# A change to a kernel

A Trainium2 kernel in raw Bass. Each change is traced through the code before it is run; then its result is given, and at the end why.

## The inputs

From the reference program:

~~~python
kernel_name = 'mk_seq_preln_d2_jaxref_r8_e67c14'
~~~

The reference program's inputs, by name, type and shape:

~~~text
L0_attn_tokens: float32 [8, 256, 128]
L0_attn_Wq: float32 [128, 256]
L0_attn_Wkv: float32 [128, 1280]
L0_attn_Wout: float32 [1024, 128]
L0_ffn_w_gate: int32 [384, 128]
L0_ffn_w_up: int32 [384, 128]
L0_ffn_w_down: int32 [128, 384]
L1_attn_W: float32 [128]
L1_attn_U: float32 [128]
L1_attn_time_mix_k: float32 [1, 1, 128]
L1_attn_time_mix_v: float32 [1, 1, 128]
L1_attn_time_mix_r: float32 [1, 1, 128]
L1_attn_Wk: float32 [128, 128]
L1_attn_Wv: float32 [128, 128]
L1_attn_Wr: float32 [128, 128]
L1_attn_Wo: float32 [128, 128]
L1_ffn_router_w: float32 [128, 8]
L1_ffn_router_b: float32 [8]
L1_ffn_w1: float32 [8, 128, 512]
L1_ffn_b1: float32 [8, 512]
L1_ffn_w2: float32 [8, 512, 128]
L1_ffn_b2: float32 [8, 128]
~~~

## The kernel

This version passes the check below. Parts that the changes do not touch are left out, as marked.

~~~python
from contextlib import ExitStack
import concourse.bass as bass
from concourse import mybir
F32 = mybir.dt.float32
BF16 = mybir.dt.bfloat16
I32 = mybir.dt.int32
U32 = mybir.dt.uint32
ALU = mybir.AluOpType
ACT = mybir.ActivationFunctionType
AX = mybir.AxisListType
P = 128
BATCH, T = 8, 256
TOKENS = BATCH * T
TILES = TOKENS // P
# ... lines 15 to 25 left out
    def count(self, per, k=0):
        n = self.c * per + k
        return max(n, 0) if isinstance(self.i, int) else self.i * (2 * per) + n
    def half(self, per, k=0):
        return self.i * per + (self.c // 2 * per + k)
class Chain:
    def __init__(self, eng, sem, base=0):
        self.eng, self.sem, self.base, self.n = eng, sem, base, 0
    def done(self, ins):
        ins.then_inc(self.sem, 1)
        self.n += 1
        return self
# ... lines 38 to 55 left out
def attention_phase(nc, x_in, Wq, Wkv, Wout, ident_in, pick_in, sel_in, halves_in, x_res, sem_of, load_next, prepare_next, ahead, wkv):
    with ExitStack() as ctx:
        def sb(name, shape, dt=F32):
            return ctx.enter_context(nc.sbuf_tensor("at_" + name, shape, dt))
        def bank(name, shape=(P, 512)):
            return ctx.enter_context(nc.psum_tensor("at_" + name, list(shape), F32))
        sem = sem_of("at")
# ... lines 63 to 66 left out
        ident = sb("ident", [P, P])
# ... lines 68 to 74 left out
        rstd = sb("rstd", [P, TILES])
# ... lines 76 to 100 left out
        xt, g_bank, u_bank, y_bank = (sim[j // 2][:, j % 2, :] for j in range(4))
# ... lines 102 to 116 left out
        out_done, x1_ready = sem("out_done"), sem("x1_ready")
# ... lines 118 to 123 left out
        LAST = BATCH - 1
# ... lines 125 to 151 left out
            def project_v(b, j, bank):
                t, half = j // 2, j % 2
                mm(bank[:, :], xnT[b % 2][:, t * P:(t + 1) * P], w_v[:, half * 512:(half + 1) * 512],
                   start=True, stop=True).then_inc(v_done, 1)
# ... lines 156 to 468 left out
        def _(dve):
# ... lines 470 to 554 left out
            def first_statistics(c):
                dve.wait_ge(x1_ready, 2 * c + 2)
                ahead.statistics(link, ahead.of_ffn, c * TPC, c)
                link.done(ahead.averages(link, ahead.of_ffn, c * TPC, (c + 1) * TPC))
# ... lines 559 to 600 left out
            ahead.hidden(dve, 1, 1, u_bank)
            scale_ob(last, 0, of_end[0])
            scale_ob(last, 1, of_end[1])
            ahead.hidden(dve, 1, 2, u_bank)
            scale_ob(last, 2, of_end[2])
            scale_ob(last, 3, of_end[3])
            ahead.add_ffn(dve, 1, y_bank)
            dve.wait_ge(ahead.xf_added, 2)
            ahead.statistics(link, ahead.of_mix, 2 * TPC, 1)
# ... lines 610 to 616 stand in the diff
            link = Chain(pool, pool_chain)
            for dst, src in ((halves[:, :], halves_in), (pick[:, :, :], pick_in), (sel_f32[:, :, :], sel_in)):
                pool.dma_start(dst, src).then_inc(picks_loaded, 16)
            g.memset(f_parts[:, :, :], 0.0).then_inc(consts_ready, 1)
            pool.wait_ge(ident_loaded, 16)
            g.tensor_copy(ident16[:, :], ident[:, :]).then_inc(consts_ready, 1)
# ... lines 623 to 684 left out
CHUNKS = 4
TPC = TILES // CHUNKS
CW = TPC * P
HIDDEN = 384
HB = HIDDEN // P
INT_SCALE = 1.0 / 127.0
class FfnInputs:
    def __init__(self, ctx, nc):
        self.w_int = ctx.enter_context(nc.sbuf_tensor("ff_w_int", [P, 3, HIDDEN], I32))
        self.w_gu = ctx.enter_context(nc.sbuf_tensor("ff_w_gu", [P, 2, HIDDEN], F32))
        self.w_dn = ctx.enter_context(nc.sbuf_tensor("ff_w_dn", [P, HB, P], F32))
        self.ident = ctx.enter_context(nc.sbuf_tensor("ff_ident", [P, P], F32))
# ... lines 697 to 710 left out
class WkvInputs:
    def __init__(self, ctx, nc):
        def sb(name, shape):
            return ctx.enter_context(nc.sbuf_tensor("wk_" + name, shape, F32))
        self.w = {m: sb("w_" + m, [P, P]) for m in ("k", "v", "r", "o")}
        self.w_old = {m: sb("w_old_" + m, [P, P]) for m in MIX}
        self.ident, self.minus = sb("ident", [P, P]), sb("minus", [P, P])
        self.cols, self.keep = sb("cols", [P, 5]), sb("keep", [P, 3])
        self.minus_u = sb("minus_u", [P, 1])
# ... lines 720 to 738 left out
EXPERTS, EXPERT_HIDDEN, CAPACITY = 8, 512, 320
# ... lines 740 to 744 left out
ROW = P + 2 * EXPERTS
FAR = 1e6
def moe_consts(np):
    tokens = np.arange(TILES, dtype=np.float32) * P + np.arange(P, dtype=np.float32)[:, None]
    return {
        "iota": np.tile(np.arange(EXPERTS, dtype=np.float32), (P, 1)),
# ... lines 751 to 755 left out
        def sb(name, shape):
            return ctx.enter_context(nc.sbuf_tensor("mo_" + name, shape, F32))
        self.ident, self.tri32 = sb("ident", [P, P]), sb("tri32", [P, P])
        self.iota, self.tokens = sb("iota", [P, EXPERTS]), sb("tokens", [P, TILES])
        self.rw, self.rb = sb("rw", [P, EXPERTS]), sb("rb", [P, EXPERTS])
# ... lines 761 to 764 left out
        self.slots = nc.dram_tensor("mo_slots", [SLOTS, ROW], F32).ap()
# ... lines 766 to 771 left out
        for dst, src in ((self.ident[:, :], a["c_ident"]), (self.rw[:, :], a["router_w"]), (self.tri32[:, :], a["tri"]),
                         (self.iota[:, :], a["iota"]), (self.tokens[:, :], a["tokens"]),
                         (self.rb[:, :], a["router_b"].partition_broadcast(P)),
                         (self.b1_rows[:, :], a["b1"].rearrange("e (k p) -> (e k) p", p=P)),
                         (self.b2[:, :], a["b2"].rearrange("e d -> (e d)").partition_broadcast(P))):
# ... lines 777 to 799 left out
            "rstd": sb("rstd", [P, n]), "a": sb("a", [P, n]), "shift": sb("shift", [P, n])}
class Ahead:
    def __init__(self, ctx, nc, ffn, x_res):
        def sb(name, shape):
            return ctx.enter_context(nc.sbuf_tensor("ah_" + name, shape, F32))
        def sem(name):
            return ctx.enter_context(nc.semaphore("ah_" + name))
        self.nc, self.ffn, self.x_res = nc, ffn, x_res
        self.xf, self.xfT = sb("xf", [P, TPC, P]), [sb(f"xfT{i}", [P, CW]) for i in range(2)]
        self.silu, self.h = [sb(f"silu{i}", [P, CW]) for i in range(HB)], sb("h", [P, HB, CW])
        self.xw, self.xwT = sb("xw", [P, TPC, P]), [sb(f"xwT{i}", [P, CW // T, T + 1]) for i in range(2)]
        self.decay = sb("decay", [P, 2])
        self.of_ffn = normal_tiles(lambda n, s: sb("lf_" + n, s), TILES)
        self.of_mix = normal_tiles(lambda n, s: sb("lm_" + n, s), 10 * TPC)
        self.decay_ready, self.prepared = sem("decay_ready"), sem("prepared")
        self.ln_f_ready, self.xf_ready, self.tf_done, self.xfT_ready = (
            sem("ln_f_ready"), sem("xf_ready"), sem("tf_done"), sem("xfT_ready"))
        self.gate_done, self.silu_ready, self.up_done, self.h_ready = (
            sem("gate_done"), sem("silu_ready"), sem("up_done"), sem("h_ready"))
        self.down_done, self.xf_added = sem("down_done"), sem("xf_added")
        self.ln_ready, self.xw_ready, self.tw_done, self.xwT_ready, self.r_done = (
            sem("ln_ready"), sem("xw_ready"), sem("tw_done"), sem("xwT_ready"), sem("r_done"))
# ... lines 822 to 826 left out
    def transpose(self, src, xt, done):
        for a in range(TPC):
            last = self.nc.tensor.transpose(xt[:, a * P:(a + 1) * P], src(a), self.ffn.ident[:, :])
        last.then_inc(done, 1)
    def transpose_f(self, pe, c, xt):
        pe.wait_ge(self.xf_ready, c + 1)
        self.transpose(lambda a: self.xf[:, a, :], xt, self.tf_done)
    def transpose_w(self, pe, c, xt):
        pe.wait_ge(self.xw_ready, c + 1)
        self.transpose(lambda a: self.xw[:, a, :], xt, self.tw_done)
    def gate(self, pe, c, k, bank):
        pe.wait_ge(self.xfT_ready, c + 1)
        if HB * c + k:
            pe.wait_ge(self.silu_ready, HB * c + k)
        self.nc.tensor.matmul(bank, self.ffn.w_gu[:, 0, k * P:(k + 1) * P], self.xfT[c % 2][:, :], start=True,
                              stop=True).then_inc(self.gate_done, 1)
    def up(self, pe, c, k, bank):
        pe.wait_ge(self.xfT_ready, c + 1)
        if HB * c + k:
            pe.wait_ge(self.h_ready, HB * c + k)
        self.nc.tensor.matmul(bank, self.ffn.w_gu[:, 1, k * P:(k + 1) * P], self.xfT[c % 2][:, :], start=True,
                              stop=True).then_inc(self.up_done, 1)
# ... lines 849 to 863 left out
    def normalize_f(self, act, c):
        act.wait_ge(self.ln_f_ready, max(c, 1))
        if c:
            act.wait_ge(self.tf_done, c)
        self.normalize(lambda a: self.xf[:, a, :], c, self.of_ffn, c * TPC, self.xf_ready)
    def normalize_w(self, act, c):
        act.wait_ge(self.ln_ready, c + 1)
        if c:
            act.wait_ge(self.tw_done, c)
        self.normalize(lambda a: self.xw[:, a, :], c, self.of_mix, 2 * c * TPC, self.xw_ready)
    def copy_f(self, act, c, xt):
        act.wait_ge(self.tf_done, c + 1)
        if c > 1:
            act.wait_ge(self.up_done, HB * (c - 1))
        self.nc.scalar.copy(self.xfT[c % 2][:, :], xt).then_inc(self.xfT_ready, 1)
    def copy_w(self, act, c, xt):
        act.wait_ge(self.tw_done, c + 1)
        if c > 1:
            act.wait_ge(self.r_done, c - 1)
        self.nc.scalar.copy(self.xwT[c % 2][:, :, 1:T + 1], xt.rearrange("p (b t) -> p b t", t=T)).then_inc(self.xwT_ready, 1)
    def silu_of(self, act, c, k, bank):
        act.wait_ge(self.gate_done, HB * c + k + 1)
        if c:
            act.wait_ge(self.h_ready, HB * (c - 1) + k + 1)
        self.nc.scalar.activation(self.silu[k][:, :], bank, ACT.Silu).then_inc(self.silu_ready, 1)
    def hidden(self, dve, c, k, bank):
        dve.wait_ge(self.silu_ready, HB * c + k + 1)
        dve.wait_ge(self.up_done, HB * c + k + 1)
        if c:
            dve.wait_ge(self.down_done, c)
        self.nc.vector.tensor_tensor(self.h[:, k, :], self.silu[k][:, :], bank, ALU.mult).then_inc(self.h_ready, 1)
    def add(self, c, y, added):
        x = self.x_res[:, c * CW:(c + 1) * CW]
        self.nc.vector.tensor_tensor(x, x, y, ALU.add).then_inc(added, 1)
    def add_ffn(self, dve, c, bank):
        dve.wait_ge(self.down_done, c + 1)
        self.add(c, bank, self.xf_added)
    def statistics(self, link, t, at, c):
        for a in range(TPC):
            n = c * TPC + a
            link.done(self.nc.vector.bn_stats(t["stats"][:, at + a, :], self.x_res[:, n * P:(n + 1) * P]))
    def averages(self, link, t, first, end):
        link.wait()
        for a in range(first, end):
            last = self.nc.vector.bn_aggr(t["mv"][:, a, :], t["stats"][:, a, :])
            if a < end - 1:
                link.done(last)
        return last
    def inverse_deviations(self, link, t, first, end, done):
        nc = self.nc
        var, rstd, a = (t[n][:, first:end] for n in ("var", "rstd", "a"))
        link.wait()
        link(nc.vector.tensor_scalar(var, t["mv"][:, first:end, 1], LN_EPS, None, ALU.add))
        rsqrt(nc, link, rstd, var, a, rstd.bitcast(I32), var.bitcast(I32))
        self.shifts(t, first, end, done)
    def shifts(self, t, first, end, done):
        self.nc.vector.scalar_tensor_tensor(t["shift"][:, first:end], t["mv"][:, first:end, 0], -1.0, t["rstd"][:, first:end],
                                            ALU.mult, ALU.mult).then_inc(done, 1)
class RouteState:
    def __init__(self, ctx, nc):
# ... lines 924 to 930 stand in the diff
        def sb(name, shape, dt=F32):
            return ctx.enter_context(nc.sbuf_tensor("mi_" + name, shape, dt))
        def bank(name):
            return ctx.enter_context(nc.psum_tensor("mi_" + name, [P, 512], F32))
        sem = sem_of("mi")
        NB = CW // T
        LAST = CHUNKS - 1
        seq = [P, NB, T]
        by_batch = lambda t: t[:, :].rearrange("p (b t) -> p b t", b=NB)
        flat = lambda t: t[:, :, :].rearrange("p b t -> p (b t)")
        full = lambda t: t[:, :, :]
        w, w_old, minus, cols, minus_u = wkv.w, wkv.w_old, wkv.minus, wkv.cols, wkv.minus_u
        decay, xwT = ahead.decay, ahead.xwT
# ... lines 944 to 946 left out
        e1b, e2b, e1, ev, inv_den, q, rw = (sb(n, seq) for n in ("e1b", "e2b", "e1", "ev", "inv_den", "q", "rw"))
        soft = sb("soft", [P, CW])
        pair = lambda n: sb(n, [P, 2, NB, T])
        here, past, total_of, scaled = pair("here"), pair("past"), pair("total"), pair("scaled")
        e2 = here[:, 1, :, :]
# ... lines 952 to 974 stand in the diff
        pp_ready, sums_ready, v_used, totals = sem("pp_ready"), sem("sums_ready"), sem("v_used"), sem("totals")
        u_ready, e_ready = sem("u_ready"), sem("e_ready")
        gate_part, log_gate, gated = sem("gate_part"), sem("log_gate"), sem("gated")
        log_ready, inv_ready, scaled_ready, rw_ready, out_done, xw_added = (
            sem("log_ready"), sem("inv_ready"), sem("scaled_ready"), sem("rw_ready"), sem("out_done"), sem("xw_added"))
# ... lines 980 to 991 stand in the diff
        @block.gpsimd
        def _(pool):
            g = nc.gpsimd
            g.memset(eps[:, :], LN_EPS).then_inc(consts, 1)
            g.memset(pp[:, :, 0:1], MIN_P).then_inc(consts, 1)
# ... lines 997 to 1028 stand in the diff
                return mm(by_batch(dst), w[m][:, :], xwT[c % 2][:, :, 1:T + 1], start=False, stop=True)
            def project_k(c):
                pe.wait_ge(wkv.prepared, 9)
                pe.wait_ge(ahead.prepared, 3)
                pe.wait_ge(xwT_ready, c + 1)
                if c:
                    pe.wait_ge(u_ready, 4 * c)
                project("k", c, d_bank).then_inc(k_done, 1)
            def subtract_max(c):
                pe.wait_ge(pp_ready, c + 1)
                mm(by_batch(d_bank), minus[:, :], pp[:, :, 0:T], start=False, stop=True, skip_group_check=True).then_inc(d_done, 1)
            def project_v(c):
                if c:
                    pe.wait_ge(v_used, c)
                project("v", c, v_bank).then_inc(v_done, 1)
            def project_r(c):
# ... lines 1045 to 1117 stand in the diff
                act.wait_ge(ahead.ln_ready, c + 3)
                ahead.normalize(lambda a: rows[:, c * TPC + a, 0:P], c, ln, (2 * c + 3) * TPC, xm_ready)
            def copy_m(c):
                act.wait_ge(tm_done, c + 1)
# ... lines 1122 to 1147 stand in the diff
                if c:
                    act.wait_ge(scaled_ready, c)
                nc.scalar.activation(full(inv_den), total_of[:, 1, :, :], ACT.Ln).then_inc(log_ready, 1)
                act.wait_ge(log_ready, c + 1)
                nc.scalar.activation(full(inv_den), full(inv_den), ACT.Exp, scale=-1.0).then_inc(inv_ready, 1)
            def gate(c):
# ... lines 1154 to 1158 left out
                nc.scalar.activation(soft[:, :], soft[:, :], ACT.Exp, scale=-1.0).then_inc(gate_part, 1)
                act.wait_ge(gate_part, 3 * c + 2)
                nc.scalar.activation(soft[:, :], soft[:, :], ACT.Ln, bias=1.0).then_inc(gate_part, 1)
# ... lines 1162 to 1225 stand in the diff
                ahead.shifts(ln, first, end, ahead.ln_ready)
            def running_max(c):
                dve.wait_ge(k_done, c + 1)
                if c:
                    dve.wait_ge(d_done, c)
                for b in range(NB):
                    done = v.tensor_tensor_scan(pp[:, b, 1:T + 1], decay[:, 1:2].to_broadcast([P, T]), by_batch(d_bank)[:, b, :],
                                                MIN_P, ALU.add, ALU.max)
# ... lines 1234 to 1236 left out
            def states(c):
# ... lines 1238 to 1240 left out
                for n, src in enumerate((ev, e2b)):
                    for b in range(NB):
                        done = v.tensor_tensor_scan(sums[:, n, b, 1:T + 1], e1b[:, b, :], src[:, b, :], 0.0, ALU.mult, ALU.add)
# ... lines 1244 to 1246 left out
            def total(c):
# ... lines 1248 to 1253 left out
            def gate(c):
                dve.wait_ge(gate_part, 3 * c + 3)
                stt(r_bank[:, :], r_bank[:, :], 0.0, soft[:, :], ALU.min, ALU.subtract).then_inc(log_gate, 1)
            def finish(c):
                dve.wait_ge(inv_ready, c + 1)
                dve.wait_ge(totals, c + 1)
                tt(scaled[:, :, :, :], total_of[:, :, :, :], inv_den[:, :, :].unsqueeze(1).to_broadcast([P, 2, NB, T]),
                   ALU.mult).then_inc(scaled_ready, 1)
                dve.wait_ge(scaled_ready, c + 1)
                link(stt(full(q), scaled[:, 1, :, :], -2.0, scaled[:, 0, :, :], ALU.add, ALU.mult))
                dve.wait_ge(gated, c + 1)
# ... lines 1265 to 1343 stand in the diff
            return ctx.enter_context(nc.sbuf_tensor("mo_" + name, shape, dt))
        def bank(name):
            return ctx.enter_context(nc.psum_tensor("mo_" + name, [P, 512], F32))
        sem = sem_of("mo")
        slots, answers, emptied, zeroed = inputs.slots, inputs.answers, inputs.emptied, inputs.zeroed
        SPP = SLOTS // P
        ident, b1_rows, b2, w1, w2 = inputs.ident, inputs.b1_rows, inputs.b2, inputs.w1, inputs.w2
        consts_loaded, w1_loaded, w2_loaded = inputs.consts_loaded, inputs.w1_loaded, inputs.w2_loaded
# ... lines 1352 to 1354 left out
        to, gate = sb("to", [P, EXPERTS * 3], U32), sb("gate", [P, EXPERTS * 3])
# ... lines 1356 to 1364 left out
        te_done, xeT_ready, up_done, gelu_ready, down_done = (
            sem("te_done"), sem("xeT_ready"), sem("up_done"), sem("gelu_ready"), sem("down_done"))
# ... lines 1367 to 1418 left out
            def up(e):
                pe.wait_ge(w1_loaded[e.par], e.half(16, 16))
                for k in range(KB):
                    pe.wait_ge(gelu_ready, e.count(KB, k - KB + 1))
                    mm(h_bank[k][:, 0:CAPACITY], w1[e.par][:, k * P:(k + 1) * P], xeT[:, bass.ds(e.count(CAPACITY), CAPACITY)],
                       start=True, stop=True).then_inc(up_done, 1)
# ... lines 1425 to 1520 left out
    half = (np.arange(P) // DK) % 2
# ... lines 1522 to 1527 left out
        x_res = ctx.enter_context(nc.sbuf_tensor("x_res", [P, TILES * P], F32))
        moe = {n: a["L1_ffn_" + n] for n in ("router_w", "router_b", "w1", "b1", "w2", "b2")}
        moe.update(c_ident=a["ident"], iota=a["iota"], tri=a["tri"], tokens=a["tokens"])
        ffn_inputs, wkv_inputs = FfnInputs(ctx, nc), WkvInputs(ctx, nc)
        ahead = Ahead(ctx, nc, ffn_inputs, x_res)
# ... lines 1533 to 1544 left out
                        a["ident"], a["pick"], a["sel"], a["halves"], x_res, sem_of, load_ffn_and_wkv, prepare, ahead, wkv_inputs)
# ... lines 1546 to 1568 left out
~~~

## The check

Each version is built for the chip and then run in the instruction-level simulator with its race detector on. The run must end, and the outputs must be finite and agree with the reference within bounds. A version can fail by a data race, a semaphore race, a deadlock, NaN or inf, wrong values, a read of memory that it has not written, or a refusal by the build. The simulator fills memory that was never written with NaN and refuses most reads of bytes that still belong to an earlier tile. The race detector takes semaphore waits and drains, with what follows from them, as order. Queue order serves between TensorE's matmuls and transposes, except in the row-tile case below; on another engine it does not order a compute instruction's write after an earlier compute instruction's read, whatever the distance. It also counts as data races, when nothing orders them, two engines on one PSUM bank and 32-partition quadrant, reads included; two matmuls from different row tiles of one tiling mode into one bank and quadrant; and two Pool instructions in which different Q7 cores both read or both write the same 16 partitions, the cores being counted from each operand's start partition. A wait on an engine's compute instruction covers its earlier compute instructions. Most reads of SBUF or PSUM bytes last written under another tensor's name are refused, padding included.

## Change 1, to the kernel above

~~~diff
--- before.py
+++ after.py
@@ -610,7 +610,6 @@
             link.done(ahead.averages(link, ahead.of_mix, 2 * TPC, 3 * TPC))
             ahead.inverse_deviations(link, ahead.of_mix, 2 * TPC, 3 * TPC, ahead.ln_ready)
             residual(last, m1)
-            first_statistics(CHUNKS - 1)
         @block.gpsimd
         def _(pool):
             g = nc.gpsimd
@@ -924,7 +923,7 @@
         def sb(name, shape, dt=F32):
             return ctx.enter_context(nc.sbuf_tensor("ro_" + name, shape, dt))
         self.rows = sb("rows", [P, TILES, ROW])
-        self.put = [sb(f"put{k}", [P, TILES], U32) for k in range(2)]
+        self.put = sb("put", [P, 2, TILES], U32)
         self.scattered = ctx.enter_context(nc.semaphore("ro_scattered"))
 def mid_phase(nc, ahead, wkv, moe, state, x_res, sem_of, load_next):
     with ExitStack() as ctx:
@@ -952,23 +951,29 @@
         rows, put, scattered = state.rows, state.put, state.scattered
         iota, tokens, rwt, rb = moe.iota, moe.tokens, moe.rw, moe.rb
         tri, ones = sb("tri", [P, P], BF16), sb("ones", [P, P], BF16)
-        far_iota, slot_base = (sb(n, [P, EXPERTS]) for n in ("far_iota", "slot_base"))
+        low_iota, bound = (sb(n, [P, EXPERTS]) for n in ("low_iota", "bound"))
+        slot_base, one_row, centring, rwc = (
+            sb("slot_base", [P, EXPERTS]), sb("one_row", [1, P]), sb("centring", [P, P]), sb("rwc", [P, EXPERTS]))
         xmT = sb("xmT", [P, CW])
-        wide = lambda n, dt=F32: sb(n, [P, TPC, EXPERTS], dt)
-        logits, eq, cand, masked, prod, over, slot = (
-            wide(n) for n in ("logits", "eq", "cand", "masked", "prod", "over", "slot"))
-        hot = [wide(f"hot{k}") for k in range(2)]
+        WIDE = 2 * TPC
+        wide = lambda n: sb(n, [P, WIDE, EXPERTS])
+        logits, expd, eq, cand, masked, over, slot = (
+            wide(n) for n in ("logits", "expd", "eq", "cand", "masked", "over", "slot"))
+        hot, prod = (sb(n, [P, 2, WIDE, EXPERTS]) for n in ("hot", "prod"))
         mask = sb("mask", [P, TILES, EXPERTS], BF16)
-        top, denom, best, expert = (sb(n, [P, TPC]) for n in ("top", "denom", "best", "expert"))
+        top, denom, best, expert = (sb(n, [P, WIDE]) for n in ("top", "denom", "best", "expert"))
+        place_of = sb("place_of", [P, 2, WIDE])
         ln = ahead.of_mix
         seed, eps = sb("seed", [P, 10 * TPC]), sb("eps", [P, 1])
         xt, g_bank, u_bank, d_bank, v_bank, r_bank, yf_bank, yw_bank = (
             bank(n) for n in ("xt", "g", "u", "d", "v", "r", "yf", "yw"))
-        N = TPC * EXPERTS
-        def route_bank(m):
-            return v_bank if m == LAST else yw_bank
-        def out_bank(c):
-            return yf_bank if c == LAST else yw_bank
+        ROUTED = ((0, 2 * TPC), (2 * TPC, 3 * TPC), (3 * TPC, TILES))
+        def route_bank(r):
+            first, end = ROUTED[r]
+            bank_of = u_bank if r == len(ROUTED) - 1 else g_bank
+            return bank_of[:, 0:(end - first) * EXPERTS].rearrange("p (t e) -> p t e", e=EXPERTS)
+        def group_of(c):
+            return max(c - 1, 0)
         consts, xm_ready, tm_done, xmT_ready = sem("consts"), sem("xm_ready"), sem("tm_done"), sem("xmT_ready")
         xf_added, xfT_ready, xwT_ready, r_done = ahead.xf_added, ahead.xfT_ready, ahead.xwT_ready, ahead.r_done
         k_done, v_done, d_done = sem("k_done"), sem("v_done"), sem("d_done")
@@ -980,12 +985,13 @@
         var_ready, log_var, seed_ready = sem("var_ready"), sem("log_var"), sem("seed_ready")
         logits_done, shifted, exp_ready = sem("logits_done"), sem("shifted"), sem("exp_ready")
         mask_ready, counts_done, routed = sem("mask_ready"), sem("counts_done"), sem("routed")
+        centred, rwc_ready = sem("centred"), sem("rwc_ready")
         chain = sem("chain")
         block = ctx.enter_context(nc.Block())
         def formed(c):
             return 2 <= c < CHUNKS
         def norm_columns(c):
-            return (2 * c + 1) * TPC, (2 * c + (3 if formed(c + 1) else 2)) * TPC
+            return (2 * c + 3) * TPC, (2 * c + (5 if formed(c + 2) else 4)) * TPC
         @block.sync
         def _(sp):
             load_next(sp)
@@ -997,32 +1003,39 @@
             g.memset(sums[:, :, :, 0:1], 0.0).then_inc(consts, 1)
             moe.make_blanks(g)
             g.memset(ones[:, :], 1.0).then_inc(consts, 1)
+            g.memset(one_row[:, :], 1.0).then_inc(consts, 1)
             pool.wait_ge(moe.consts_loaded, 16 * 8)
+            g.tensor_scalar(centring[:, :], moe.ident[:, :], -1.0 / P, None, ALU.add).then_inc(consts, 1)
             g.tensor_copy(tri[:, :], moe.tri32[:, :]).then_inc(consts, 1)
-            g.tensor_scalar(far_iota[:, :], iota[:, :], float(EXPERTS), None, ALU.add).then_inc(consts, 1)
+            g.tensor_scalar(low_iota[:, :], iota[:, :], -float(EXPERTS), None, ALU.add).then_inc(consts, 1)
             g.tensor_scalar(slot_base[:, :], iota[:, :], float(CAPACITY), -1.0, ALU.mult, ALU.add).then_inc(consts, 1)
+            g.tensor_scalar(bound[:, :], iota[:, :], float(CAPACITY), CAPACITY - 1.0, ALU.mult, ALU.add).then_inc(consts, 1)
             pool.wait_ge(moe.emptied, 16)
-            for c in range(CHUNKS):
+            for r, (first, end) in enumerate(ROUTED):
+                pool.wait_ge(routed, r + 1)
+                pool.wait_ge(xm_ready, end // TPC)
                 for k in range(2):
-                    pool.wait_ge(routed, 2 * c + k + 1)
-                    for t in range(c * TPC, c * TPC + TPC):
-                        g.indirect_dma_start(moe.slots, bass.IndirectOffsetOnAxis(put[k][:, t:t + 1], 0), rows[:, t, :], None,
+                    for t in range(first, end):
+                        g.indirect_dma_start(moe.slots, bass.IndirectOffsetOnAxis(put[:, k, t:t + 1], 0), rows[:, t, :], None,
                                              bounds_check=SLOTS - 1, oob_is_err=False).then_inc(scattered, 16)
         @block.tensor
         def _(pe):
             mm = nc.tensor.matmul
             def transpose_m(c):
-                pe.wait_ge(xm_ready, c + 1)
-                pe.wait_ge(xfT_ready, CHUNKS)
-                pe.wait_ge(xwT_ready, min(c + 2, CHUNKS))
-                ahead.transpose(lambda a: rows[:, c * TPC + a, 0:P], xt, tm_done)
+                pe.wait_ge(xw_added, c + 1)
+                if c == 0:
+                    pe.wait_ge(xfT_ready, CHUNKS)
+                elif c < LAST:
+                    pe.wait_ge(xwT_ready, c + 2)
+                else:
+                    pe.wait_ge(xmT_ready, c)
+                ahead.transpose(lambda a: x_res[:, (c * TPC + a) * P:(c * TPC + a + 1) * P], xt, tm_done)
             def transpose_w(c):
                 if c > 1:
-                    pe.wait_ge(xfT_ready, CHUNKS)
                     pe.wait_ge(xmT_ready, c - 1)
                 ahead.transpose_w(pe, c, xt)
             def transpose_f(c):
-                pe.wait_ge(xwT_ready, c - 1)
+                pe.wait_ge(xwT_ready, 2)
                 ahead.transpose_f(pe, c, xt)
             def project(m, c, dst):
                 mm(by_batch(dst), w_old[m][:, :], xwT[c % 2][:, :, 0:T], start=True, stop=False)
@@ -1045,73 +1058,100 @@
                 if c:
                     pe.wait_ge(rw_ready, c)
                 project("r", c, r_bank).then_inc(r_done, 1)
+            def gate(c, k, bank):
+                pe.wait_ge(ahead.xfT_ready, c + 1)
+                pe.wait_ge(ahead.silu_ready, HB * c + max(k - 1, 0))
+                mm(bank[:, :], ahead.ffn.w_gu[:, 0, k * P:(k + 1) * P], ahead.xfT[c % 2][:, :], start=True,
+                   stop=True).then_inc(ahead.gate_done, 1)
+            def up(c, k, bank):
+                if bank is yf_bank and formed(c - 1):
+                    pe.wait_ge(xf_added, c)
+                pe.wait_ge(ahead.h_ready, HB * c + max(k - 1, 0))
+                mm(bank[:, :], ahead.ffn.w_gu[:, 1, k * P:(k + 1) * P], ahead.xfT[c % 2][:, :], start=True,
+                   stop=True).then_inc(ahead.up_done, 1)
             def output(c):
                 pe.wait_ge(rw_ready, c + 1)
-                if c == LAST:
-                    pe.wait_ge(xf_added, CHUNKS)
-                elif c:
-                    pe.wait_ge(routed, 2 * c)
+                if c:
+                    pe.wait_ge(xw_added, c)
+                else:
+                    pe.wait_ge(ahead.silu_ready, HB * CHUNKS)
                 for a in range(TPC):
-                    done = mm(out_bank(c)[:, a * P:(a + 1) * P], flat(rw)[:, a * P:(a + 1) * P], w["o"][:, :], start=True, stop=True)
+                    done = mm(yw_bank[:, a * P:(a + 1) * P], flat(rw)[:, a * P:(a + 1) * P], w["o"][:, :], start=True, stop=True)
                 done.then_inc(out_done, 1)
+            def centre():
+                pe.wait_ge(consts, 10)
+                pe.wait_ge(ahead.silu_ready, HB * CHUNKS)
+                mm(g_bank[:, 0:EXPERTS], centring[:, :], rwt[:, :], start=True, stop=True).then_inc(centred, 1)
             def logit(c):
-                pe.wait_ge(moe.consts_loaded, 16 * 8)
+                pe.wait_ge(rwc_ready, 1)
                 pe.wait_ge(xmT_ready, c + 1)
                 if c == LAST:
-                    pe.wait_ge(v_used, CHUNKS)
-                else:
-                    pe.wait_ge(xw_added, c + 1)
+                    pe.wait_ge(ahead.h_ready, HB * CHUNKS)
+                elif c > 1:
+                    pe.wait_ge(routed, group_of(c))
+                at = c * TPC - ROUTED[group_of(c)][0]
                 for a in range(TPC):
-                    last = mm(route_bank(c)[:, a * EXPERTS:(a + 1) * EXPERTS], xmT[:, a * P:(a + 1) * P], rwt[:, :], start=True, stop=True)
+                    last = mm(route_bank(group_of(c))[:, at + a, :], xmT[:, a * P:(a + 1) * P], rwc[:, :], start=True, stop=True)
                 last.then_inc(logits_done, 1)
-            def count(c):
-                pe.wait_ge(consts, 7)
-                pe.wait_ge(mask_ready, c + 1)
-                place = route_bank(c)[:, 0:N].rearrange("p (t e) -> p t e", e=EXPERTS)
-                last = mm(place, tri[:, :], mask[:, c * TPC:(c + 1) * TPC, :], start=True, stop=False)
-                for t in range((c + 1) * TPC - 1):
-                    first = max(t - c * TPC + 1, 0)
-                    width = [P, TPC - first, EXPERTS]
-                    last = mm(place[:, first:TPC, :], ones[:, :], mask[:, t:t + 1, :].to_broadcast(width),
-                              start=False, stop=t == (c + 1) * TPC - 2)
+            def count(r):
+                first, end = ROUTED[r]
+                n = end - first
+                pe.wait_ge(mask_ready, r + 1)
+                place = route_bank(r)
+                mm(place, one_row[0:1, :], slot_base[0:1, :].unsqueeze(1).to_broadcast([1, n, EXPERTS]), start=True, stop=False)
+                mm(place, tri[:, :], mask[:, first:end, :], start=False, stop=False)
+                for t in range(end - 1):
+                    at = max(t - first + 1, 0)
+                    last = mm(place[:, at:n, :], ones[:, :], mask[:, t:t + 1, :].to_broadcast([P, n - at, EXPERTS]),
+                              start=False, stop=t == end - 2)
                 last.then_inc(counts_done, 1)
-            def period(c):
-                hidden, ahead_of, behind = formed(c + 2), c < LAST, c > 0
-                if c <= LAST:
-                    subtract_max(c)
-                if hidden:
-                    ahead.up(pe, c + 2, 0, u_bank[:, :])
-                if c <= LAST:
-                    project_v(c)
-                if hidden:
-                    ahead.up(pe, c + 2, 1, u_bank[:, :])
-                if c <= LAST:
-                    project_r(c)
-                if behind:
-                    transpose_m(c - 1)
-                    logit(c - 1)
-                if hidden:
-                    ahead.up(pe, c + 2, 2, u_bank[:, :])
-                if ahead_of:
-                    transpose_w(c + 1)
-                    project_k(c + 1)
-                if c == LAST:
-                    output(c)
-                if hidden:
-                    ahead.down(pe, c + 2, yf_bank[:, :])
-                if formed(c + 3):
-                    transpose_f(c + 3)
-                    ahead.gate(pe, c + 3, 0, g_bank[:, :])
-                if behind:
-                    count(c - 1)
-                if c < LAST:
-                    output(c)
-                if formed(c + 3):
-                    ahead.gate(pe, c + 3, 1, g_bank[:, :])
-                    ahead.gate(pe, c + 3, 2, g_bank[:, :])
             project_k(0)
-            for c in range(CHUNKS + 1):
-                period(c)
+            subtract_max(0)
+            transpose_w(1)
+            project_v(0)
+            project_r(0)
+            up(2, 0, u_bank)
+            up(2, 1, yf_bank)
+            project_k(1)
+            transpose_f(3)
+            project_v(1)
+            up(2, 2, u_bank)
+            gate(3, 0, g_bank)
+            subtract_max(1)
+            gate(3, 1, yw_bank)
+            gate(3, 2, g_bank)
+            ahead.down(pe, 2, yf_bank[:, :])
+            output(0)
+            project_r(1)
+            up(3, 0, u_bank)
+            centre()
+            transpose_m(0)
+            logit(0)
+            up(3, 1, yf_bank)
+            transpose_w(2)
+            project_v(2)
+            project_k(2)
+            up(3, 2, u_bank)
+            subtract_max(2)
+            ahead.down(pe, 3, yf_bank[:, :])
+            output(1)
+            project_r(2)
+            transpose_m(1)
+            logit(1)
+            transpose_w(3)
+            project_v(3)
+            project_k(3)
+            output(2)
+            subtract_max(3)
+            count(0)
+            project_r(3)
+            transpose_m(2)
+            logit(2)
+            output(3)
+            count(1)
+            transpose_m(3)
+            logit(3)
+            count(2)
         @block.scalar
         def _(act):
             def normalize_m(c):
@@ -1122,26 +1162,26 @@
                 if c:
                     act.wait_ge(logits_done, c)
                 nc.scalar.copy(xmT[:, :], xt[:, :]).then_inc(xmT_ready, 1)
-            def weigh(c):
+            def weigh(c, half):
                 act.wait_ge(d_done, c + 1)
-                for half, exps in enumerate(((full(e1b), full(e2b)), (full(e1), e2))):
-                    below, above = ((decay[:, 0:1], decay[:, 1:2]), (cols[:, 1:2], minus_u[:, :]))[half]
-                    if c and half:
-                        act.wait_ge(totals, c)
-                    elif c:
-                        act.wait_ge(sums_ready, 2 * c)
-                    for n, (scale, bias) in enumerate(((1.0, below), (-1.0, above))):
-                        if c:
-                            act.wait_ge(e_ready, 4 * (c - 1) + 2 * half + n + 1)
-                        nc.scalar.activation(full(u[2 * half + n]), by_batch(d_bank), ACT.Relu, scale=scale, bias=bias).then_inc(u_ready, 1)
-                    for n, dst in enumerate(exps):
-                        act.wait_ge(u_ready, 4 * c + 2 * half + n + 1)
-                        nc.scalar.activation(dst, full(u[2 * half + n]), ACT.Exp, scale=-1.0).then_inc(e_ready, 1)
+                exps = ((full(e1b), full(e2b)), (full(e1), e2))[half]
+                below, above = ((decay[:, 0:1], decay[:, 1:2]), (cols[:, 1:2], minus_u[:, :]))[half]
+                if c and half:
+                    act.wait_ge(totals, c)
+                elif c:
+                    act.wait_ge(sums_ready, 2 * c)
+                for n, (scale, bias) in enumerate(((1.0, below), (-1.0, above))):
+                    if c:
+                        act.wait_ge(e_ready, 4 * (c - 1) + 2 * half + n + 1)
+                    nc.scalar.activation(full(u[2 * half + n]), by_batch(d_bank), ACT.Relu, scale=scale, bias=bias).then_inc(u_ready, 1)
+                for n, dst in enumerate(exps):
+                    act.wait_ge(u_ready, 4 * c + 2 * half + n + 1)
+                    nc.scalar.activation(dst, full(u[2 * half + n]), ACT.Exp, scale=-1.0).then_inc(e_ready, 1)
             def seeds(c):
                 first, end = norm_columns(c)
-                act.wait_ge(var_ready, c)
+                act.wait_ge(var_ready, c + 1)
                 nc.scalar.activation(ln["var"][:, first:end], ln["mv"][:, first:end, 1], ACT.Ln, bias=eps[:, :]).then_inc(log_var, 1)
-                act.wait_ge(log_var, c)
+                act.wait_ge(log_var, c + 1)
                 nc.scalar.activation(seed[:, first:end], ln["var"][:, first:end], ACT.Exp, scale=-0.5).then_inc(seed_ready, 1)
             def invert(c):
                 act.wait_ge(totals, c + 1)
@@ -1162,64 +1202,81 @@
             def open_gate(c):
                 act.wait_ge(log_gate, c + 1)
                 nc.scalar.activation(r_bank[:, :], r_bank[:, :], ACT.Exp).then_inc(gated, 1)
-            def exp_logits(c):
-                act.wait_ge(shifted, c + 1)
-                nc.scalar.activation(full(logits), full(logits), ACT.Exp).then_inc(exp_ready, 1)
-            def period(c):
-                behind, ahead_of = c > 0, c < LAST
-                if c == 0:
-                    ahead.normalize_w(act, 1)
-                if c <= LAST:
-                    weigh(c)
-                if behind:
-                    seeds(c)
-                if c <= LAST:
-                    gate(c)
-                if c == 0:
-                    ahead.copy_w(act, 1, xt[:, :])
-                if formed(c + 3):
-                    ahead.normalize_f(act, c + 3)
-                if behind:
-                    normalize_m(c - 1)
-                    copy_m(c - 1)
-                if c <= LAST:
-                    invert(c)
-                    open_gate(c)
-                if behind and ahead_of:
-                    ahead.normalize_w(act, c + 1)
-                    ahead.copy_w(act, c + 1, xt[:, :])
-                if formed(c + 3):
-                    ahead.copy_f(act, c + 3, xt[:, :])
-                if behind:
-                    exp_logits(c - 1)
-                if formed(c + 3):
-                    for k in range(HB):
-                        ahead.silu_of(act, c + 3, k, g_bank[:, :])
-                    nc.scalar.preload_act_table_set("natural_log_exp_and_others")
+            def exp_logits(r):
+                n = ROUTED[r][1] - ROUTED[r][0]
+                act.wait_ge(shifted, r + 1)
+                if r:
+                    act.wait_ge(routed, r)
+                nc.scalar.activation(expd[:, 0:n, :], logits[:, 0:n, :], ACT.Exp).then_inc(exp_ready, 1)
             nc.scalar.preload_act_table_set("natural_log_exp_and_others")
             act.wait_ge(consts, 3)
-            for c in range(CHUNKS + 1):
-                period(c)
+            ahead.normalize_w(act, 1)
+            weigh(0, 0)
+            ahead.copy_w(act, 1, xt[:, :])
+            weigh(0, 1)
+            gate(0)
+            ahead.normalize_f(act, 3)
+            invert(0)
+            open_gate(0)
+            ahead.copy_f(act, 3, xt[:, :])
+            for k, bank_of in enumerate((g_bank, yw_bank, g_bank)):
+                ahead.silu_of(act, 3, k, bank_of[:, :])
+            nc.scalar.preload_act_table_set("natural_log_exp_and_others")
+            weigh(1, 0)
+            weigh(1, 1)
+            act.wait_ge(centred, 1)
+            nc.scalar.copy(rwc[:, :], g_bank[:, 0:EXPERTS]).then_inc(rwc_ready, 1)
+            copy_m(0)
+            seeds(0)
+            gate(1)
+            ahead.normalize_w(act, 2)
+            ahead.copy_w(act, 2, xt[:, :])
+            invert(1)
+            open_gate(1)
+            normalize_m(0)
+            weigh(2, 0)
+            weigh(2, 1)
+            copy_m(1)
+            seeds(1)
+            gate(2)
+            ahead.normalize_w(act, 3)
+            ahead.copy_w(act, 3, xt[:, :])
+            invert(2)
+            open_gate(2)
+            exp_logits(0)
+            normalize_m(1)
+            weigh(3, 0)
+            weigh(3, 1)
+            copy_m(2)
+            seeds(2)
+            gate(3)
+            normalize_m(2)
+            invert(3)
+            open_gate(3)
+            exp_logits(1)
+            copy_m(3)
+            seeds(3)
+            normalize_m(3)
+            exp_logits(2)
         @block.vector
         def _(dve):
             v = nc.vector
             link = Chain(dve, chain)
             tt, stt = v.tensor_tensor, v.scalar_tensor_tensor
-            def add_hidden(c):
+            def add_ffn(c):
                 ahead.add_ffn(dve, c, yf_bank[:, :])
                 dve.wait_ge(xf_added, c + 1)
                 ahead.statistics(link, ln, 2 * c * TPC, c)
-            def variances(c):
-                m = c - 1
-                dve.wait_ge(out_done, m + 1)
-                ahead.add(m, out_bank(m)[:, :], xw_added)
-                dve.wait_ge(xw_added, m + 1)
-                ahead.statistics(link, ln, (2 * m + 3) * TPC, m)
+            def add_output(c):
+                dve.wait_ge(out_done, c + 1)
+                ahead.add(c, yw_bank[:, :], xw_added)
+                dve.wait_ge(xw_added, c + 1)
+                ahead.statistics(link, ln, (2 * c + 3) * TPC, c)
                 ahead.averages(link, ln, *norm_columns(c)).then_inc(var_ready, 1)
             def inverse_deviations(c):
                 first, end = norm_columns(c)
                 var, rstd, a, y = ln["mv"][:, first:end, 1], ln["rstd"][:, first:end], ln["a"][:, first:end], seed[:, first:end]
-                dve.wait_ge(seed_ready, c)
+                dve.wait_ge(seed_ready, c + 1)
                 link(stt(a, var, LN_EPS, y, ALU.add, ALU.mult))
                 link(stt(a, a, -0.5, y, ALU.mult, ALU.mult))
                 link(stt(rstd, a, 1.5, y, ALU.add, ALU.mult))
@@ -1265,79 +1322,111 @@
                 if c:
                     dve.wait_ge(out_done, c)
                 stt(full(rw), full(q), -1.0, by_batch(r_bank), ALU.mult, ALU.mult).then_inc(rw_ready, 1)
-            shape = [P, TPC, EXPERTS]
-            each = lambda t: t[:, :].unsqueeze(1).to_broadcast(shape)
-            every = lambda t: t.unsqueeze(2).to_broadcast(shape)
-            def shift(c):
-                dve.wait_ge(moe.consts_loaded, 16 * 8)
-                dve.wait_ge(logits_done, c + 1)
-                link(tt(full(logits), route_bank(c)[:, 0:N].rearrange("p (t e) -> p t e", e=EXPERTS), each(rb), ALU.add))
-                link(v.reduce_max(top[:, :], full(logits), AX.X))
-                tt(full(logits), full(logits), every(top[:, :]), ALU.subtract).then_inc(shifted, 1)
-            def choose(c):
-                dve.wait_ge(consts, 7)
-                dve.wait_ge(exp_ready, c + 1)
-                gates = rows[:, c * TPC:(c + 1) * TPC, P:P + EXPERTS]
-                link(v.reduce_sum(denom[:, :], full(logits), AX.X))
-                link(v.reciprocal(denom[:, :], denom[:, :]))
-                link(tt(gates, full(logits), every(denom[:, :]), ALU.mult))
+            def shape_of(r):
+                return [P, ROUTED[r][1] - ROUTED[r][0], EXPERTS]
+            def shift(r):
+                first, end = ROUTED[r]
+                n, shape = end - first, shape_of(r)
+                own = logits[:, 0:n, :]
+                dve.wait_ge(logits_done, end // TPC)
+                for c in range(first // TPC, end // TPC):
+                    at, to = c * TPC - first, (2 * c + 3) * TPC
+                    link(tt(own[:, at:at + TPC, :], route_bank(r)[:, at:at + TPC, :],
+                            ln["rstd"][:, to:to + TPC].unsqueeze(2).to_broadcast([P, TPC, EXPERTS]), ALU.mult))
+                link(tt(own, own, rb[:, :].unsqueeze(1).to_broadcast(shape), ALU.add))
+                link(v.reduce_max(top[:, 0:n], own, AX.X))
+                tt(own, own, top[:, 0:n].unsqueeze(2).to_broadcast(shape), ALU.subtract).then_inc(shifted, 1)
+                dve.wait_ge(shifted, r + 1)
+            def choose(r):
+                first, end = ROUTED[r]
+                n, shape = end - first, shape_of(r)
+                every = lambda t: t[:, 0:n].unsqueeze(2).to_broadcast(shape)
+                low = low_iota[:, :].unsqueeze(1).to_broadcast(shape)
+                own = lambda t: t[:, 0:n, :]
+                link(stt(own(cand), own(logits), 0.0, low, ALU.is_equal, ALU.mult))
                 for k in range(2):
-                    source = full(masked) if k else gates
-                    link(v.reduce_max(best[:, :], source, AX.X))
-                    link(tt(full(eq), source, every(best[:, :]), ALU.is_equal))
-                    link(v.scalar_tensor_tensor(full(cand), full(eq), -float(EXPERTS), each(far_iota), ALU.mult, ALU.add))
-                    link(v.tensor_reduce(expert[:, :], full(cand), AX.X, ALU.min))
-                    link(tt(full(hot[k]), each(iota), every(expert[:, :]), ALU.is_equal))
-                    if k == 0:
-                        link(v.scalar_tensor_tensor(full(masked), full(hot[0]), -2.0, gates, ALU.mult, ALU.add))
-                tt(mask[:, c * TPC:(c + 1) * TPC, :], full(hot[0]), full(hot[1]), ALU.add).then_inc(mask_ready, 1)
-                link(v.scalar_tensor_tensor(rows[:, c * TPC:(c + 1) * TPC, P + EXPERTS:ROW], full(hot[1]), float(TOKENS),
-                                            every(tokens[:, c * TPC:(c + 1) * TPC]), ALU.mult, ALU.add))
-            def place(c):
-                dve.wait_ge(counts_done, c + 1)
-                places = route_bank(c)[:, 0:N].rearrange("p (t e) -> p t e", e=EXPERTS)
-                link.done(v.tensor_scalar(full(over), places, float(CAPACITY), FAR, ALU.is_gt, ALU.mult))
-                link(tt(full(slot), places, each(slot_base), ALU.add))
-                link(tt(full(slot), full(slot), full(over), ALU.add))
-                for k in range(2):
-                    link(tt(full(prod), full(hot[k]), full(slot), ALU.mult))
-                    link(v.reduce_sum(top[:, :], full(prod), AX.X))
-                    v.tensor_copy(put[k][:, c * TPC:(c + 1) * TPC], top[:, :]).then_inc(routed, 1)
-                    dve.wait_ge(routed, 2 * c + k + 1)
-            def period(c):
-                hidden = formed(c + 2)
-                running_max(c)
-                if c:
-                    variances(c)
-                if hidden:
-                    ahead.hidden(dve, c + 2, 0, u_bank[:, :])
-                states(c)
-                if hidden:
-                    ahead.hidden(dve, c + 2, 1, u_bank[:, :])
-                if c:
-                    inverse_deviations(c)
-                total(c)
-                if hidden:
-                    ahead.hidden(dve, c + 2, 2, u_bank[:, :])
-                gate(c)
-                finish(c)
-                if c:
-                    shift(c - 1)
-                if c == LAST:
-                    variances(c + 1)
-                    inverse_deviations(c + 1)
-                if hidden:
-                    add_hidden(c + 2)
-                if c:
-                    choose(c - 1)
-                    place(c - 1)
+                    if k:
+                        dve.wait_ge(exp_ready, r + 1)
+                        link(stt(own(masked), hot[:, 0, 0:n, :], -2.0, own(expd), ALU.mult, ALU.add))
+                        link(v.reduce_max(best[:, 0:n], own(masked), AX.X))
+                        link(tt(own(eq), own(masked), every(best), ALU.is_equal))
+                        link(tt(own(cand), own(eq), low, ALU.mult))
+                    link(v.tensor_reduce(expert[:, 0:n], own(cand), AX.X, ALU.min))
+                    link(tt(hot[:, k, 0:n, :], low, every(expert), ALU.is_equal))
+                tt(mask[:, first:end, :], hot[:, 0, 0:n, :], hot[:, 1, 0:n, :], ALU.add).then_inc(mask_ready, 1)
+            def softmax(r):
+                first, end = ROUTED[r]
+                n, shape = end - first, shape_of(r)
+                link(v.reduce_sum(denom[:, 0:n], expd[:, 0:n, :], AX.X))
+                link(v.reciprocal(denom[:, 0:n], denom[:, 0:n]))
+                link.done(tt(rows[:, first:end, P:P + EXPERTS], expd[:, 0:n, :], denom[:, 0:n].unsqueeze(2).to_broadcast(shape), ALU.mult))
+                link.done(stt(rows[:, first:end, P + EXPERTS:ROW], hot[:, 1, 0:n, :], float(TOKENS),
+                              tokens[:, first:end].unsqueeze(2).to_broadcast(shape), ALU.mult, ALU.add))
+            def place(r):
+                first, end = ROUTED[r]
+                n, shape = end - first, shape_of(r)
+                own = lambda t: t[:, 0:n, :]
+                both = [P, 2, n, EXPERTS]
+                dve.wait_ge(counts_done, r + 1)
+                link(tt(own(over), route_bank(r), bound[:, :].unsqueeze(1).to_broadcast(shape), ALU.is_gt))
+                link(stt(own(slot), own(over), FAR, route_bank(r), ALU.mult, ALU.add))
+                link(tt(prod[:, :, 0:n, :], hot[:, :, 0:n, :], own(slot).unsqueeze(1).to_broadcast(both), ALU.mult))
+                link(v.reduce_sum(place_of[:, :, 0:n], prod[:, :, 0:n, :], AX.X))
+                v.tensor_copy(put[:, :, first:end], place_of[:, :, 0:n]).then_inc(routed, 1)
+                dve.wait_ge(routed, r + 1)
+            dve.wait_ge(consts, 3)
+            running_max(0)
+            ahead.statistics(link, ahead.of_ffn, LAST * TPC, LAST)
+            link.done(ahead.averages(link, ahead.of_ffn, LAST * TPC, TILES))
             ahead.inverse_deviations(link, ahead.of_ffn, LAST * TPC, TILES, ahead.ln_f_ready)
-            dve.wait_ge(consts, 3)
-            for c in range(CHUNKS):
-                period(c)
-            shift(LAST)
-            choose(LAST)
-            place(LAST)
+            states(0)
+            total(0)
+            ahead.hidden(dve, 2, 0, u_bank[:, :])
+            gate(0)
+            ahead.hidden(dve, 2, 1, yf_bank[:, :])
+            running_max(1)
+            ahead.hidden(dve, 2, 2, u_bank[:, :])
+            finish(0)
+            add_ffn(2)
+            add_output(0)
+            states(1)
+            inverse_deviations(0)
+            total(1)
+            ahead.hidden(dve, 3, 0, u_bank[:, :])
+            gate(1)
+            ahead.hidden(dve, 3, 1, yf_bank[:, :])
+            ahead.hidden(dve, 3, 2, u_bank[:, :])
+            running_max(2)
+            finish(1)
+            add_ffn(3)
+            add_output(1)
+            dve.wait_ge(consts, 10)
+            states(2)
+            inverse_deviations(1)
+            total(2)
+            gate(2)
+            shift(0)
+            finish(2)
+            running_max(3)
+            choose(0)
+            softmax(0)
+            place(0)
+            add_output(2)
+            states(3)
+            inverse_deviations(2)
+            total(3)
+            gate(3)
+            shift(1)
+            finish(3)
+            choose(1)
+            add_output(3)
+            softmax(1)
+            inverse_deviations(3)
+            place(1)
+            shift(2)
+            choose(2)
+            softmax(2)
+            place(2)
 def moe_phase(nc, inputs, state, a, out, x_res, sem_of):
     with ExitStack() as ctx:
         def sb(name, shape, dt=F32):
~~~

### Trace

1. Hunks in order.
- Attention DVE tail: `first_statistics(CHUNKS - 1)` goes; it waited on `x1_ready`.
- `RouteState.put`: one [P,2,TILES] U32 tensor.
- Mid buffers: `low_iota`, `bound`, `one_row`, `centring`, `rwc`, `expd`, `place_of`; wide tiles double to 8 token tiles; `hot` and `prod` become 4-D. `ROUTED` = (0,8),(8,12),(12,16); `route_bank` is g, g, u.
- New semaphores `centred`, `rwc_ready`; `norm_columns` is shifted by one chunk.
- Pool: three more `consts`; the scatter loops over groups.
- PE: straight-line order, local `gate`/`up` with banks g, yw, u, yf; `transpose_m` reads `x_res`; logits use `rwc`; `count` adds a K=1 matmul.
- ACT: `weigh` is split by half, `exp_logits` writes `expd`, straight-line order.
- DVE: `add_ffn`, `add_output`, `shift`, `choose`, `softmax`, `place`, straight-line order.

2. `consts` count. Pool order: eps 1, pp 2, sums 3, ones 4, one_row 5, centring 6, tri 7, low_iota 8, slot_base 9, bound 10. The old count was 7 with far_iota instead of low_iota and bound, so 7+3=10 agrees with `wait_ge(consts, 10)` on PE (`centre`) and DVE. `consts_loaded` is waited on by Pool before number 6, so `rwt`, `rb` and `tokens` follow from consts 10. All Pool operands start at partition 0.

3. Chunk 3 FFN statistics. They now run in the mid phase after `running_max(0)`. The last `x_res` write is `residual(last, m1)` in the earlier block, on the same engine. The phase end is not printed, but the mid phase already reuses all eight banks and `x_res` across it. The statistics use `link.done`, `averages` begins with `link.wait()`, and `inverse_deviations` waits again. `ln_f_ready` reaches 3, as `normalize_f(3)` asks. The removed block takes its own wait along, and no waiter of its chain counts is printed.

4. Column arithmetic. `norm_columns(0)` = tiles 12..20 (m0, w2); (1) = 20..28 (m1, w3); (2) = 28..32; (3) = 36..40. Is w2 filled before averaging? `add_ffn(2)` writes stats at 4*TPC=16, before `add_output(0)`. `add_ffn(3)` at 24 precedes `add_output(1)`. `ln_ready` becomes 3,4,5,6; `normalize_w(2)` wants 3, `normalize_w(3)` 4, `normalize_m(c)` c+3. All meet.

5. FFN banks.
- `up(2,0,u)` waits for h_ready 6, `up(2,1,yf)` 6 (`formed(1)` false, first use of yf), `up(2,2,u)` 7, that is, after `hidden(2,0)` read u.
- `down(2)` writes yf, which `hidden(2,1)` reads. The waits of `down` are left out, but PE has by then passed `subtract_max(1)` on pp_ready 2, and `running_max(1)` follows `hidden(2,1)` on DVE; a wait covers earlier instructions.
- `up(3,0,u)` waits for h_ready 9; `up(3,1,yf)` for xf_added 3; `up(3,2,u)` for 10. `down(3)` follows `subtract_max(2)`, whose pp_ready 3 comes after `hidden(3,2)`.
- `gate(3,0,g)` waits for silu_ready 9, `gate(3,1,yw)` 9, `gate(3,2,g)` 10. `output(0)` and `centre` wait for silu_ready 12, so yw and g are free.
- Local `up` drops the xfT wait: for chunk 3 `gate(3,0)` made it; chunk 2's `xfT` was used by its gates in the earlier phase.

6. xt bank chain. `transpose_w(1)` → copy_w(1), xwT_ready 2 → `transpose_f(3)` → xfT_ready 4 → `transpose_m(0)` → xmT_ready 1 → `transpose_w(2)` → xwT_ready 3 → `transpose_m(1)` → xmT_ready 2 → `transpose_w(3)` → xwT_ready 4 → `transpose_m(2)` → xmT_ready 3 → `transpose_m(3)`. Each write waits for the previous reader. `transpose_m` waits for xw_added c+1, the last write of that `x_res` chunk.

7. Deadlock, first trips. ACT reaches `copy_f(3)` after `open_gate(0)`; that needs log_gate 1 from DVE `gate(0)`, after `hidden(2,0)` (up_done 7, already issued). DVE `running_max(1)` needs k_done 2, before `transpose_f(3)` on PE. `silu_of(3,2)` needs h_ready 9 and gate_done 12; PE passes `subtract_max(1)` first. `output(0)` needs rw_ready 1 and silu_ready 12; neither depends on it. `centre` precedes `transpose_m(0)`, which needs `add_output(0)`; ACT waits for `centred` only after `weigh(1,*)`. `inverse_deviations(0)` needs seeds(0), after `copy_m(0)`; DVE has already done `add_output(0)`. Closed.

8. Middle and last. `transpose_w(2)` needs ln_ready 3 through `normalize_w(2)`; DVE gives it before `hidden(3,0)`. `count(0)` needs mask_ready 1: DVE `choose(0)` needs exp_ready 1, and ACT `exp_logits(0)` follows `copy_w(3)`, whose transpose precedes `count(0)` on PE. `running_max(3)` precedes `choose(0)`, and PE has issued `project_k(3)` by then. `logit(2)` waits for routed 1, after `place(0)`; `inverse_deviations(2)` needs copy_m(2), fed by `transpose_m(2)` before it. `choose(1)` needs exp_ready 2 (shifted 2, routed 1). `inverse_deviations(3)` needs `copy_m(3)`, after `count(1)` (mask_ready 2, already given) and `add_output(3)`. `exp_logits(2)` needs routed 2, from `place(1)` before `shift(2)`. No cycle.

9. Does routing share banks safely? g: `rwc` copy closes with rwc_ready before logit(0); logits 0 and 1 fill tiles 0..7; DVE reads after logits_done 2; `count(0)` follows mask_ready 1; `place(0)` follows counts_done; `logit(2)` waits for routed 1. u: logit(3) waits for h_ready 12.

10. The `count` group. The K=1 matmul (start) writes slot_base over n*8 columns, up to 64; the tri and ones matmuls add. The PSUM page of the Trainium skill says a matmul without `first_mm` adds where the bit is set, and the start set those bits. r=0: t=0..6, at=1..7; r=1: t=0..10, at=0 until t=7, then 1..3; r=2: t=0..14. Could the K=1 matmul be another row tile? It starts at row 0, as the full-height ones do, so it is no second row position of one tiling mode. Small risk.

11. Values. centring = I-1/P, symmetric, so x·rwc*rstd equals the normalized logit. `cand` is low (-8..-1) at the maximum, otherwise 0; the minimum gives the lowest index. The second pick uses expd-2*hot. place = 320e-1+count; bound = 320e+319, so count 321 overflows, and FAR exceeds SLOTS. Same rule as before. `prod` merges to few dimensions; each DVE instruction has one PSUM input.

12. Reuse hazards. `logits` rewritten by `shift(1)`: exp_ready 1 was waited on in `choose(0)`. `expd`: ACT waits for routed r. `hot` read by the unwaited `softmax` rows write: the next `link` in `place` waits for the chain. `rows`: Pool waits for routed r+1 and xm_ready 2, 3, 4. `xmT`: logits_done c. `xwT[0]` rewrite by copy_w(2): r_done 1, after k and v.

13. SBUF grows by some 3 KiB per partition; the total cannot be formed.

14. Forecast: a pass. The riskiest access is `down(2)` on yf_bank against `hidden(2,1)`, closed by `pe.wait_ge(pp_ready, c + 1)` in `subtract_max(1)`. The residue lies in left-out lines (`total`, `states`), SBUF space and the K=1 matmul.

Verdict before the run: it passes the check (chance of passing: 79 in 100).

### Result

The version failed with a data race.

~~~text
RaceCondition: Single-core race (core 0)
WRITE(ah_xwT0) without proper synchronization with prior op READ(ah_xwT0) which is PE instruction #1032, but this WRITE is only synchronized with PE instructions through #1030.
Prior Instruction I-3511 :  PE Matmult out=[dt.float32@mi_v_set:[[512, 128], [1, 512]]] in=[dt.float32@ah_xwT0_set+1:[[514, 128], [257, 2], [1, 256]], dt.float32@wk_w_v_set:[[128, 128], [1, 128]]] start_tensor_calc=False stop_tensor_calc=True tile_size=(128, 128) tile_position=(0, 0)  update:S[mi_v_done]++1
Current Instruction I-3757 : ACT TensorCopy wait:S[ah_r_done]>=1 out=[dt.float32@ah_xwT0_set+1:[[514, 128], [257, 2], [1, 256]]] in=[dt.float32@mi_xt_set:[[512, 128], [1, 512]]]  update:S[ah_xwT_ready]++1
~~~

## Trying a fix

The ACT write waiting for `ah_r_done` 1 is `copy_w(2)`. Its transpose wait, `tw_done` 3, orders it after `transpose_w(2)` too. The PE read #1032 fills `mi_v` from `ah_xwT0` at offset 1: the second matmul of `project_v(2)`. If #1030 is the last transpose, #1031 is its first matmul. `project_v(0)` is excluded, preceding `project_r(0)`.

`project_v` has no `xwT_ready` wait; it relied on `project_k` going first. The new order puts `project_v(2)` between `transpose_w(2)` and `project_k(2)`, so it may read chunk 0's `xwT`. `project_v(3)` has the same slip with `ah_xwT1`. Step 12 checked only the older readers.

The repair must supply `xwT_ready` c+1 before each v projection. Waiting inside `project_v` covers both calls and keeps the order. Every `project_r(c)` already follows `project_k(c)`.

~~~diff
--- before.py
+++ after.py
@@ -1052,4 +1052,5 @@
                 mm(by_batch(d_bank), minus[:, :], pp[:, :, 0:T], start=False, stop=True, skip_group_check=True).then_inc(d_done, 1)
             def project_v(c):
+                pe.wait_ge(xwT_ready, c + 1)
                 if c:
                     pe.wait_ge(v_used, c)
~~~

A pass is expected. `project_v(2)` and `project_v(3)` now follow `copy_w(2)` and `copy_w(3)`. The following `project_k` makes the same wait, and neither copy needs the v projection of its own chunk, so no cycle appears. Chunks 0 and 1 find the count already reached. No buffer or semaphore is added. The remaining risk is a fault that the race hid: the K=1 matmul in `count`, or the left-out lines of `total` and `gate`. Chance of passing: 77 in 100.

The patched version passed the check.

The run confirms that the wait in `project_v` cures the race: the v projections now read the new chunk's data. The patched version was not run on a chip. The order added is no more than the data need, and the change keeps its order of calls. `project_v(3)` was mended by the same line, so no run tested it alone. Calling `project_k` before `project_v` for chunks 2 and 3 would supply the same order.

## Why change 1 failed

The deciding rule comes from the code and the message: a reader of a buffer that another engine refills must be ordered after the refill, by a wait of its own or by an earlier one that its engine has passed, and no semaphore orders this pair. A chip would be harmed too: the overview page of the Trainium skill says engines run in parallel unless a semaphore stands between them, so v could be formed from old data or a mixture. The old `period` ran `project_k(c + 1)` before the next period's `project_v`.

The trace in hindsight. Step 12 stopped short: "`xwT[0]` rewrite by copy_w(2): r_done 1, after k and v." That holds for chunk 0's readers, but `project_v(2)` reads `xwT[0]` too, and the step took its wait for the new data for granted. Step 6 listed xwT_ready 3 only as an ordering for the xt bank, and step 8 credited `project_k(3)` without asking what PE issues before it. The preceding PE waits do not help: `transpose_w(2)` asks for xmT_ready 1 and xw_ready 3, and the earlier `up`, `logit` and `output` waits give no xwT_ready 3.

Step 14 wrongly forecast a pass and ranked the wrong access as riskiest: the `down(2)` order it chose was not what failed. The recounted totals of steps 2, 4 and 5 stand. The K=1 matmul, kept as a small risk in step 10, is also in the patched version, which passes.

To carry over. When a change reorders calls on one engine, list for each moved call the data waits inside it and those it used to inherit from an earlier call. Check each reader of a buffer that is refilled against the new write as well as the write against old readers.
